# A change to a kernel

A Trainium2 kernel in Tile for eight cores. Each change is traced through the code before it is run; then its result is given, and at the end why.

## The inputs

From the reference program:

~~~python
kernel_name = 'mk_macaron_d1_jaxref_r8_032874'
_drawn_inputs = setup_float32
def setup_float32(seed: int=0):
    np.random.seed(seed)
    _w = jnp.asarray
    def _L0_attn_setup():
        import jax, jax.numpy as jnp
        import numpy as np
        BATCH, SEQ, D_MODEL, N_HEADS, D_HEAD = (2, 256, 256, 16, 128)
        ATTN_SCALE = np.sqrt(D_HEAD).astype(np.float32)
        IGNORE = jnp.float32(-100000.0)
        key = jax.random.key(0)
        ks = jax.random.split(key, 5)
        init = 1.0 / np.sqrt(D_MODEL)
        return {'x': jax.random.normal(ks[0], (BATCH, SEQ, D_MODEL), jnp.float32), 'W_Q': jax.random.normal(ks[1], (N_HEADS, D_MODEL, D_HEAD), jnp.float32) * init, 'W_K': jax.random.normal(ks[2], (N_HEADS, D_MODEL, D_HEAD), jnp.float32) * init, 'W_V': jax.random.normal(ks[3], (N_HEADS, D_MODEL, D_HEAD), jnp.float32) * init, 'W_O': jax.random.normal(ks[4], (N_HEADS, D_HEAD, D_MODEL), jnp.float32) * init, 'b_Q': jnp.zeros((N_HEADS, D_HEAD), jnp.float32), 'b_K': jnp.zeros((N_HEADS, D_HEAD), jnp.float32), 'b_V': jnp.zeros((N_HEADS, D_HEAD), jnp.float32), 'b_O': jnp.zeros((D_MODEL,), jnp.float32)}
    _L0_attn_in = _L0_attn_setup()
    def _L0_ffn_setup():
        import jax, jax.numpy as jnp
        import numpy as np
        H = 256
        E = 8
        TOP_K = 2
        I_MOE = 176
        I_SH = 704
        BS, NT = (2, 64)
        key = jax.random.key(0)
        ks = jax.random.split(key, 7)
        s = lambda d: (1.0 / np.sqrt(d)).astype(np.float32)
        return {'hidden_states': jax.random.normal(ks[0], (BS, NT, H), jnp.float32), 'gate_w': jax.random.normal(ks[1], (E, H), jnp.float32) * s(H), 'w1': jax.random.normal(ks[2], (E, 2 * I_MOE, H), jnp.float32) * s(H), 'w2': jax.random.normal(ks[3], (E, H, I_MOE), jnp.float32) * s(I_MOE), 'shared_gate_up_w': jax.random.normal(ks[4], (2 * I_SH, H), jnp.float32) * s(H), 'shared_down_w': jax.random.normal(ks[5], (H, I_SH), jnp.float32) * s(I_SH), 'shared_gate_w': jax.random.normal(ks[6], (1, H), jnp.float32) * s(H)}
    _L0_ffn_in = _L0_ffn_setup()
    _d = {'L0_attn_x': _L0_attn_in['x'], 'L0_attn_W_Q': _L0_attn_in['W_Q'], 'L0_attn_W_K': _L0_attn_in['W_K'], 'L0_attn_W_V': _L0_attn_in['W_V'], 'L0_attn_W_O': _L0_attn_in['W_O'], 'L0_attn_b_Q': _L0_attn_in['b_Q'], 'L0_attn_b_K': _L0_attn_in['b_K'], 'L0_attn_b_V': _L0_attn_in['b_V'], 'L0_attn_b_O': _L0_attn_in['b_O'], 'L0_ffn_gate_w': _L0_ffn_in['gate_w'], 'L0_ffn_w1': _L0_ffn_in['w1'], 'L0_ffn_w2': _L0_ffn_in['w2'], 'L0_ffn_shared_gate_up_w': _L0_ffn_in['shared_gate_up_w'], 'L0_ffn_shared_down_w': _L0_ffn_in['shared_down_w'], 'L0_ffn_shared_gate_w': _L0_ffn_in['shared_gate_w']}
    _x0 = _d['L0_attn_x']
    _d['L0_attn_x'] = jax.random.normal(jax.random.fold_in(jax.random.key(0), 1), (4, 256, 256), dtype=_x0.dtype)
    del _x0
    return _d
def setup_float32(seed=0):
    import zlib
    import numpy as np
    out = dict(_drawn_inputs(seed))
    spreads = {'L0_attn_b_Q': (0.0, 0.1),
     'L0_attn_b_K': (0.0, 0.1),
     'L0_attn_b_V': (0.0, 0.1),
     'L0_attn_b_O': (0.0, 0.1)}
    factors = {}
    for name, (base, spread) in spreads.items():
        noise = np.random.default_rng([zlib.crc32(name.encode()), seed]).standard_normal(out[name].shape)
        drawn = base * np.exp(spread * noise) if base else spread * noise
        out[name] = jnp.asarray(drawn.astype(out[name].dtype))
    for name, factor in factors.items():
        out[name] = (out[name] * factor).astype(out[name].dtype)
    return out
def setup_inputs():
    return {k: jnp.asarray(v).astype(jnp.bfloat16) for k, v in setup_float32(0).items()}
~~~

## The kernel

This version passes the check below. Lines that stand in the diff are not repeated here, as marked.

~~~python
from concourse import mybir
import concourse.bass as bass
from concourse.libnrt import logical_to_physical_core_id, get_fabric, PhysicalAddress
BF = mybir.dt.bfloat16
F32 = mybir.dt.float32
ALU = mybir.AluOpType
AF = mybir.ActivationFunctionType
AX = mybir.AxisListType
NH = 8
SCALE = 1.0 / (128.0 ** 0.5)
EPS = 1e-5
def input_shard_spec():
    return {
        "L0_attn_x": (("core_a", "core_b"), None, None),
        "L0_attn_W_Q": ("hbm", None, None),
        "L0_attn_W_K": ("hbm", None, None),
        "L0_attn_W_V": ("hbm", None, None),
        "L0_attn_W_O": ("hbm", None, None),
        "L0_attn_b_Q": ("hbm", None),
        "L0_attn_b_K": ("hbm", None),
        "L0_attn_b_V": ("hbm", None),
        "L0_ffn_w1": ("hbm", None, None),
        "L0_ffn_w2": ("hbm", None, None),
        "L0_ffn_shared_down_w": (None, "hbm"),
    }
def phys_of(arm, r):
    return logical_to_physical_core_id(arm.logical - arm.logical % 8 + r) % 8
def mask_between(arm, src, dst):
    a = PhysicalAddress(arm.pa.node_id, arm.pa.rid, src)
    b = PhysicalAddress(arm.pa.node_id, arm.pa.rid, dst)
    return get_fabric().get_dma_mask(arm.pa.rid, int(a.se_id), arm.pa.rid, int(b.se_id))
def kernel(tc, ins, outs):
    nc = tc.nc
    out = outs[0]
    x_in = ins["L0_attn_x"]
    gate_w = ins["L0_ffn_gate_w"]
    gu_w = ins["L0_ffn_shared_gate_up_w"]
    POOL = [mybir.EngineType.Pool]
    with (
        tc.sbuf_pool(name="per", bufs=1) as per,
        tc.sbuf_pool(name="work", bufs=2) as work,
        tc.sbuf_pool(name="small", bufs=4) as small,
        tc.psum_pool(name="ps", bufs=1) as ps,
    ):
        def P(shape, dt, name):
            return per.tile(shape, dt, name=name)
# ... lines 47 to 66 stand in the diff
        sgn = P([88, 4, 256], BF, "sgn")
        sun = P([88, 4, 256], BF, "sun")
        w2n = P([128, 4, 2, 176], BF, "w2n")
        w2c = P([128, 2, 1056], BF, "w2c")
        wq = P([128, NH, 2, 128], BF, "wq")
        wk = P([128, NH, 2, 128], BF, "wk")
        wv = P([128, NH, 2, 128], BF, "wv")
        wo = P([128, NH, 256], BF, "wo")
        bqkv = P([24, 128], BF, "bqkv")
        bo = P([1, 256], BF, "bo")
        nc.sync.dma_start(out=x[:], in_=x_in[0].rearrange("(j p) d -> p j d", p=128))
        w1f = ins["L0_ffn_w1"].rearrange("e i h -> (e i) h").rearrange("(c p) h -> p c h", p=128)
        for g in range(3):
            nc.sync.dma_start(out=w1n[g][:], in_=w1f[:, 4 * g:min(4 * g + 4, 11), :])
        pid = nc.scalar.partition_id()
        par = pid % 2
        nc.scalar.dma_start(out=gwn[8:9, :], in_=ins["L0_ffn_shared_gate_w"][:, :])
        nc.scalar.dma_start(out=gwn[0:4, :], in_=gate_w[bass.ds(par * 4, 4), :])
        nc.scalar.dma_start(out=gwn[4:8, :], in_=gate_w[bass.ds(4 - par * 4, 4), :])
        nc.scalar.dma_start(out=sgn[:], in_=gu_w[bass.ds(par * 352, 352), :].rearrange("(c p) h -> p c h", p=88))
        nc.scalar.dma_start(out=sun[:], in_=gu_w[bass.ds(par * 352 + 704, 352), :].rearrange("(c p) h -> p c h", p=88))
        nc.sync.dma_start(out=w2n[:], in_=ins["L0_ffn_w2"].rearrange("e (p b) i -> p e b i", b=2))
        nc.sync.dma_start(out=w2c[:, :, 704:1056], in_=ins["L0_ffn_shared_down_w"].rearrange("(p b) i -> p b i", b=2))
        nc.sync.dma_start(out=wq[:], in_=ins["L0_attn_W_Q"].rearrange("h (p j) e -> p h j e", j=2))
        nc.sync.dma_start(out=wk[:], in_=ins["L0_attn_W_K"].rearrange("h (p j) e -> p h j e", j=2))
        for i, n in enumerate(("L0_attn_b_Q", "L0_attn_b_K", "L0_attn_b_V")):
            nc.sync.dma_start(out=bqkv[8 * i:8 * i + 8, :], in_=ins[n][:, :])
        nc.sync.dma_start(out=wv[:], in_=ins["L0_attn_W_V"].rearrange("h (p j) e -> p h j e", j=2))
        nc.sync.dma_start(out=wo[:], in_=ins["L0_attn_W_O"].rearrange("h e d -> e h d"))
        nc.sync.dma_start(out=bo[:], in_=ins["L0_attn_b_O"].rearrange("(a d) -> a d", a=1))
        CH = [128] * 8 + [32]
        w1T = P([128, 2, 1408], BF, "w1T")
        sT = P([128, 2, 2, 352], BF, "sT")
        w2T = P([128, 9, 256], BF, "w2T")
# ... lines 101 to 111 stand in the diff
                nc.scalar.copy(out=out_, in_=in_)
# ... lines 113 to 138 stand in the diff
                nc.tensor.transpose(tp[:, j * 16:j * 16 + 9], gwn[:, j::2], ident[0:9, 0:9])
            evac(gwT[:], tp[:, 0:32].rearrange("p (j c) -> p j c", j=2)[:, :, 0:9], "v")
        def prep_w1(g):
            n = 4 if g < 2 else 3
            tp = tp_tile()
            for c in range(n):
                for j in range(2):
                    nc.tensor.transpose(tp[:, j * 512 + c * 128:j * 512 + (c + 1) * 128], w1n[g][:, c, j::2], ident[:])
            for j in range(2):
                evac(w1T[:, j, g * 512:g * 512 + n * 128], tp[:, j * 512:j * 512 + n * 128], "va"[j])
        def prep_s(u):
            src = (sgn, sun)[u]
            tp = tp_tile()
# ... lines 152 to 158 stand in the diff
        def prep_w2(g):
            tp = tp_tile()
            ks = range(4 * g, min(4 * g + 4, 9))
            for n, k in enumerate(ks):
                for b in range(2):
# ... lines 164 to 170 stand in the diff
                nc.tensor.matmul(lg[:, 0:9], lhsT=xT[:, j, t * 128:(t + 1) * 128], rhs=gwT[:, j, :], start=(j == 0), stop=(j == 1))
            l = small.tile([128, 16], F32, name="l", tag="l")
            nc.vector.tensor_copy(out=l[:, 0:9], in_=lg[:, 0:9])
            top = small.tile([128, 8], F32, name="top", tag="top")
            nc.vector.max(out=top[:], in_=l[:, 0:8])
            nh = small.tile([128, 1], F32, name="nh", tag="nh")
            nc.vector.tensor_scalar(out=nh[:], in0=top[:, 0:1], scalar1=top[:, 1:2], scalar2=-0.5, op0=ALU.add, op1=ALU.mult)
            th = small.tile([128, 8], F32, name="th", tag="th")
            nc.scalar.activation(out=th[:, 0:4], in_=l[:, 0:4], func=AF.Tanh, bias=nh[:, 0:1], scale=1.0)
            nc.scalar.activation(out=th[:, 4:5], in_=l[:, 8:9], func=AF.Tanh, scale=0.5)
            mk = small.tile([128, 4], F32, name="mk", tag="mk")
            nc.vector.tensor_scalar(out=mk[:], in0=l[:, 0:4], scalar1=top[:, 1:2], scalar2=None, op0=ALU.is_ge)
            c = small.tile([128, 8], F32, name="c", tag="c")
            nc.vector.scalar_tensor_tensor(out=c[:, 0:4], in0=th[:, 0:4], scalar=1.0, in1=mk[:], op0=ALU.add, op1=ALU.mult)
            nc.vector.tensor_scalar(out=c[:, 4:5], in0=th[:, 4:5], scalar1=1.0, scalar2=None, op0=ALU.add)
            return c
        class FFN:
# ... lines 188 to 225 stand in the diff
                    nc.tensor.matmul(acc[:, 0:256], lhsT=self.hT[0:CH[k], k, :], rhs=w2T[0:CH[k], k, :],
                                     start=(n == 0), stop=(n == 8))
                return acc[:, 0:256].rearrange("t (b p) -> t p b", b=2)
        def nat(ap):
# ... lines 230 to 415 stand in the diff
~~~

## The check

Each version is built for the chip and then run in the instruction-level simulator with its race detector on. The run must end, and the outputs must be finite and agree with the reference within bounds. A version can fail by a data race, a semaphore race, a deadlock, NaN or inf, wrong values, a read of memory that it has not written, or a refusal by the build. The simulator fills memory that was never written with NaN and refuses most reads of bytes that still belong to an earlier tile. Tile gives a tile its slot at its first write; tiles of one tag take their slots in the order in which the code first writes them, while other ready work may be reordered; a deadlock over slots is found when the kernel is built.

## Change 1, to the kernel above

~~~diff
--- before.py
+++ after.py
@@ -47,20 +47,23 @@
         warm = P([128, 2], F32, "warm")
         nc.vector.memset(warm[:], 0.0)
         nc.scalar.activation(out=warm[:, 1:2], in_=warm[:, 0:1], func=AF.Silu)
+        wz = P([128, 512], BF, "wz")
+        nc.vector.memset(wz[:], 0.0)
+        gat = P([128, 8, 2, 256], BF, "gat")
+        hs_ = [P([128, 1152], BF, f"h{t}") for t in range(2)]
         ident = P([128, 128], BF, "ident")
-        cm = [P([128, 4, 128], BF, "cm0"), P([128, 2, 256], BF, "cm1")]
+        cm = P([128, 4, 128], BF, "cm")
         ones = P([1, 128], BF, "ones")
+        mhalf = P([128, 2], F32, "mhalf")
         nc.gpsimd.memset(ident[:], 0.0)
         nc.gpsimd.affine_select(out=ident[:], in_=ident[:], compare_op=ALU.not_equal, fill=1.0,
                                 base=0, pattern=[[-1, 128]], channel_multiplier=1)
-        for t in range(2):
-            K = 128 * (t + 1)
-            nc.gpsimd.memset(cm[t][:], 0.0)
-            nc.gpsimd.affine_select(out=cm[t][:], in_=cm[t][:], compare_op=ALU.is_ge, fill=-1e30,
-                                    base=K - 128, pattern=[[0, 512 // K], [-1, K]], channel_multiplier=1)
-        nc.gpsimd.memset(ones[:], 0.5)
-        mhalf = P([128, 1], F32, "mhalf")
         nc.gpsimd.memset(mhalf[:], -0.5)
+        def late_consts():
+            nc.gpsimd.memset(cm[:], 0.0)
+            nc.gpsimd.affine_select(out=cm[:], in_=cm[:], compare_op=ALU.is_ge, fill=-1e30,
+                                    base=0, pattern=[[0, 4], [-1, 128]], channel_multiplier=1)
+            nc.gpsimd.memset(ones[:], 0.5)
         x = P([128, 2, 256], BF, "x")
         w1n = [P([128, 4, 256], BF, "w1n0"), P([128, 4, 256], BF, "w1n1"), P([128, 3, 256], BF, "w1n2")]
         gwn = P([9, 256], BF, "gwn")
@@ -101,11 +104,7 @@
         gwT = P([128, 2, 9], BF, "gwT")
         bT = P([128, 24], F32, "bT")
         bqs = P([128, 8], F32, "bqs")
-        cnt = [0]
-        def evac(out_, in_, eng=None):
-            if eng is None:
-                eng = "v" if cnt[0] % 2 == 0 else "a"
-                cnt[0] += 1
+        def evac(out_, in_, eng):
             if eng == "v":
                 nc.vector.tensor_copy(out=out_, in_=in_)
             else:
@@ -113,26 +112,39 @@
         def tp_tile():
             return ps.tile([128, 1024], BF, name="tp", tag="tp", bufs=2)
         def mm_tile():
-            return ps.tile([128, 2, 512], F32, name="mm", tag="mm", bufs=2)
+            return ps.tile([128, 512], F32, name="mm", tag="mm", bufs=4)
         def acc_tile():
             return ps.tile([128, 512], F32, name="acc", tag="acc", bufs=2)
-        def ln(src, dst):
-            st = small.tile([128, 6], F32, name="st", tag="st")
-            mv = small.tile([128, 2], F32, name="mv", tag="mv")
-            rs = small.tile([128, 1], F32, name="rs", tag="rs")
-            nc.vector.bn_stats(out=st[:], in_=src)
-            nc.vector.bn_aggr(out=mv[:], in_=st[:])
-            nc.vector.tensor_scalar(out=mv[:, 1:2], in0=mv[:, 1:2], scalar1=EPS, scalar2=None, op0=ALU.add)
-            nc.gpsimd.tensor_tensor(out=rs[:], in0=mv[:, 1:2], in1=mhalf[:], op=ALU.pow)
-            nc.vector.tensor_scalar(out=dst, in0=src, scalar1=mv[:, 0:1], scalar2=rs[:, 0:1],
-                                    op0=ALU.subtract, op1=ALU.mult)
-        def ln_T(src, xT, t):
-            xn = work.tile([128, 256], BF, name="xn", tag="xn")
-            ln(src, xn[:])
-            tp = tp_tile()
-            for j in range(2):
-                nc.tensor.transpose(tp[:, j * 128:(j + 1) * 128], xn[:, j::2], ident[:])
-            evac(xT[:, :, t * 128:(t + 1) * 128], tp[:, 0:256].rearrange("p (j t) -> p j t", j=2), "v")
+        def warm_pe(n):
+            wt = acc_tile()
+            for _ in range(n):
+                nc.tensor.matmul(wt[:], lhsT=wz[:, 0:128], rhs=wz[:], start=True, stop=True)
+        class LN:
+            def __init__(self, srcs, xT, ts):
+                self.srcs, self.xT, self.ts, n = srcs, xT, ts, len(srcs)
+                self.mv = small.tile([128, n, 2], F32, name="mv", tag="mv")
+                self.rs = small.tile([128, n], F32, name="rs", tag="rs")
+            def stats(self):
+                n, mv = len(self.srcs), self.mv
+                for i, src in enumerate(self.srcs):
+                    st = small.tile([128, 6], F32, name="st", tag="st")
+                    nc.vector.bn_stats(out=st[:], in_=src)
+                    nc.vector.bn_aggr(out=mv[:, i, :], in_=st[:])
+                nc.vector.tensor_scalar(out=mv[:, :, 1], in0=mv[:, :, 1], scalar1=EPS, scalar2=None, op0=ALU.add)
+                nc.gpsimd.tensor_tensor(out=self.rs[:], in0=mv[:, :, 1], in1=mhalf[:, 0:n], op=ALU.pow)
+            def apply(self):
+                self.xn = []
+                for i, src in enumerate(self.srcs):
+                    xn = work.tile([128, 256], BF, name="xn", tag="xn", bufs=3)
+                    nc.vector.tensor_scalar(out=xn[:], in0=src, scalar1=self.mv[:, i, 0:1], scalar2=self.rs[:, i:i + 1],
+                                            op0=ALU.subtract, op1=ALU.mult)
+                    self.xn.append(xn)
+            def transpose(self):
+                for xn, t in zip(self.xn, self.ts):
+                    tp = tp_tile()
+                    for j in range(2):
+                        nc.tensor.transpose(tp[:, j * 128:(j + 1) * 128], xn[:, j::2], ident[:])
+                    evac(self.xT[:, :, t * 128:(t + 1) * 128], tp[:, 0:256].rearrange("p (j t) -> p j t", j=2), "v")
         def prep_gate():
             tp = tp_tile()
             for j in range(2):
@@ -152,7 +164,7 @@
             for c in range(4):
                 for j in range(2):
                     nc.tensor.transpose(tp[:, j * 352 + c * 88:j * 352 + (c + 1) * 88], src[:, c, j::2], ident[0:88, 0:88])
-            evac(sT[:, :, u, :], tp[:, 0:704].rearrange("p (j c) -> p j c", j=2), "va"[u])
+            evac(sT[:, :, u, :], tp[:, 0:704].rearrange("p (j c) -> p j c", j=2), "av"[u])
         def pack_w2():
             for e in range(4):
                 nc.gpsimd.tensor_copy(out=w2c[:, :, e * 176:(e + 1) * 176], in_=w2n[:, e, :, :])
@@ -164,7 +176,7 @@
                     nc.tensor.transpose(tp[0:CH[k], n * 256 + b * 128:n * 256 + (b + 1) * 128],
                                         w2c[:, b, k * 128:k * 128 + CH[k]], ident[:])
             m = len(ks)
-            evac(w2T[0:CH[ks[0]], ks[0]:ks[0] + m, :].rearrange("p c d -> p (c d)"), tp[0:CH[ks[0]], 0:m * 256], "vav"[g])
+            evac(w2T[0:CH[ks[0]], ks[0]:ks[0] + m, :].rearrange("p c d -> p (c d)"), tp[0:CH[ks[0]], 0:m * 256], "vaa"[g])
         def gating(xT, t):
             lg = ps.tile([128, 512], F32, name="lg", tag="acc", bufs=2)
             for j in range(2):
@@ -188,38 +200,41 @@
             def __init__(self, xT, t):
                 self.xT, self.t = xT, t
                 self.xt = [xT[:, j, t * 128:(t + 1) * 128] for j in range(2)]
-                self.h = work.tile([128, 1056], BF, name="h", tag="h")
+                self.h = hs_[t]
                 self.hT = work.tile([128, 9, 128], BF, name="hT", tag="hT")
             def gate(self):
                 self.c = gating(self.xT, self.t)
             def up(self, q):
-                mm = mm_tile()
+                mm = [mm_tile() for _ in range(2)]
                 for b in range(2):
                     for j in range(2):
-                        rhs = w1T[:, j, (2 * q + b) * 352:(2 * q + b + 1) * 352] if q < 2 else sT[:, j, b, :]
-                        nc.tensor.matmul(mm[:, b, 0:352], lhsT=self.xt[j], rhs=rhs, start=(j == 0), stop=(j == 1))
-                sg = work.tile([128, 2, 176], BF, name="sg", tag="sg")
-                h, c = self.h, self.c
+                        if q < 2:
+                            rhs = w1T[:, j, :].rearrange("p (e c) -> p e c", c=352)[:, 2 * q:2 * q + 2, b * 176:(b + 1) * 176]
+                            o = mm[b][:, 0:352].rearrange("p (e c) -> p e c", c=176)
+                        else:
+                            rhs, o = sT[:, j, b, :], mm[b][:, 0:352]
+                        nc.tensor.matmul(o, lhsT=self.xt[j], rhs=rhs, start=(j == 0), stop=(j == 1))
+                sg = work.tile([128, 352], BF, name="sg", tag="sg", bufs=3)
+                nc.scalar.activation(out=sg[:], in_=mm[0][:, 0:352], func=AF.Silu)
+                self.sg, self.u = sg, mm[1]
+            def mul(self, q):
+                h, c, sg, u = self.h, self.c, self.sg, self.u
                 if q < 2:
-                    nc.scalar.activation(out=sg[:], in_=mm[:, :, 0:176], func=AF.Silu)
                     for b in range(2):
                         e = 2 * q + b
-                        nc.vector.scalar_tensor_tensor(out=h[:, e * 176:(e + 1) * 176], in0=sg[:, b, :], scalar=c[:, e:e + 1],
-                                                       in1=mm[:, b, 176:352], op0=ALU.mult, op1=ALU.mult)
+                        nc.vector.scalar_tensor_tensor(out=h[:, e * 176:(e + 1) * 176], in0=sg[:, b * 176:(b + 1) * 176],
+                                                       scalar=c[:, e:e + 1], in1=u[:, b * 176:(b + 1) * 176],
+                                                       op0=ALU.mult, op1=ALU.mult)
                 else:
-                    sgf = sg[:].rearrange("p a b -> p (a b)")
-                    nc.scalar.activation(out=sgf, in_=mm[:, 0, 0:352], func=AF.Silu)
-                    nc.vector.scalar_tensor_tensor(out=h[:, 704:1056], in0=sgf, scalar=c[:, 4:5],
-                                                   in1=mm[:, 1, 0:352], op0=ALU.mult, op1=ALU.mult)
-            def tr(self, q):
+                    nc.vector.scalar_tensor_tensor(out=h[:, 704:1056], in0=sg[:], scalar=c[:, 4:5],
+                                                   in1=u[:, 0:352], op0=ALU.mult, op1=ALU.mult)
+            def tr(self, q, eng):
                 ks = (range(0, 2), range(2, 5), range(5, 9))[q]
                 tp = tp_tile()
                 for n, k in enumerate(ks):
-                    nc.tensor.transpose(tp[0:CH[k], n * 128:(n + 1) * 128], self.h[:, k * 128:k * 128 + CH[k]], ident[:])
-                m = 3 if q == 2 else len(ks)
-                evac(self.hT[:, ks[0]:ks[0] + m, :].rearrange("p c d -> p (c d)"), tp[:, 0:m * 128], "vva"[q])
-                if q == 2:
-                    evac(self.hT[0:32, 8, :], tp[0:32, 384:512], "v")
+                    nc.tensor.transpose(tp[:, n * 128:(n + 1) * 128], self.h[:, k * 128:(k + 1) * 128], ident[:])
+                m = len(ks)
+                evac(self.hT[:, ks[0]:ks[0] + m, :].rearrange("p c d -> p (c d)"), tp[:, 0:m * 128], eng)
             def down(self):
                 acc = acc_tile()
                 for n, k in enumerate(range(9)):
@@ -230,186 +245,268 @@
             return ap.rearrange("t (p b) -> t p b", b=2)
         rcv1 = P([128, 2, 256], BF, "rcv1")
         rcv2 = P([128, 2, 256], BF, "rcv2")
-        gat = P([128, 8, 2, 256], BF, "gat")
-        nc.gpsimd.memset(gat[:], 0.0)
         snd = [P([128, 2, 256], BF, f"snd{i}") for i in range(3)]
-        with tc.collective(replica_groups=[list(range(8))], shared_outs=[rcv1[:], rcv2[:], gat[:]], sems=6) as cc:
-            def pair_send(dst, src, sem):
-                for arm in tc.SwitchCoreId(POOL, n=128):
-                    p = phys_of(arm, (arm.logical % 8) ^ 1)
-                    cc.remote_dma(dst, src, remote_sem=sem, pid=p, routing_id=arm.pa.rid,
-                                  dma_engine_mask=mask_between(arm, arm.pa.pnc, p))
-                cc.wait_inc(sem, 16, acquire=[dst])
-            x1 = P([128, 2, 256], F32, "x1")
-            x2 = P([128, 2, 256], F32, "x2")
-            xT0 = P([128, 2, 256], BF, "xT0")
-            xT1 = P([128, 2, 256], BF, "xT1")
-            xT2 = P([128, 2, 256], BF, "xT2")
-            V = P([128, 2, NH, 128], BF, "V")
-            qT = P([128, 2, NH, 128], BF, "qT")
-            kT = P([128, NH, 256], BF, "kT")
-            zT = P([128, 2, NH, 128], BF, "zT")
-            pn = [P([128, NH, 128], BF, "pn0"), P([128, NH, 256], BF, "pn1")]
-            def finish1(t, f):
-                acc = f.down()
-                nc.scalar.activation(out=nat(snd[0][:, t, :]), in_=acc, func=AF.Copy, scale=0.25)
-                pair_send(rcv1[:, t, :], snd[0][:, t, :], cc.sems[t])
-                nc.vector.scalar_tensor_tensor(out=nat(x1[:, t, :]), in0=acc, scalar=0.25, in1=nat(x[:, t, :]),
-                                               op0=ALU.mult, op1=ALU.add)
-                nc.vector.tensor_add(x1[:, t, :], x1[:, t, :], rcv1[:, t, :])
-                ln_T(x1[:, t, :], xT1, t)
+        def send(dst, src, sem):
+            for arm in tc.SwitchCoreId(POOL, n=128):
+                p = phys_of(arm, (arm.logical % 8) ^ 1)
+                cc.remote_dma(dst, src, remote_sem=sem, pid=p, routing_id=arm.pa.rid,
+                              dma_engine_mask=mask_between(arm, arm.pa.pnc, p))
+        x1 = P([128, 2, 256], F32, "x1")
+        x2 = P([128, 2, 256], F32, "x2")
+        xT0 = P([128, 2, 256], BF, "xT0")
+        xT1 = P([128, 2, 256], BF, "xT1")
+        xT2 = P([128, 2, 256], BF, "xT2")
+        V = P([128, 2, NH, 128], BF, "V")
+        qT = P([128, 2, NH, 128], BF, "qT")
+        kT = P([128, NH, 256], BF, "kT")
+        zT = P([128, 2, NH, 128], BF, "zT")
+        def proj_qk(t, g):
+            ts = slice(t * 128, (t + 1) * 128)
+            mm = [mm_tile() for _ in range(2)]
+            for i, w in enumerate((wq, wk)):
+                for hh in range(4):
+                    for j in range(2):
+                        nc.tensor.matmul(mm[i][:, hh * 128:(hh + 1) * 128], lhsT=w[:, 4 * g + hh, j, :],
+                                         rhs=xT1[:, j, ts], start=(j == 0), stop=(j == 1))
+            nc.vector.scalar_tensor_tensor(
+                out=qT[:, t, 4 * g:4 * g + 4, :], in0=mm[0][:].rearrange("p (h q) -> p h q", h=4), scalar=SCALE,
+                in1=bqs[:, 4 * g:4 * g + 4].unsqueeze(2).to_broadcast([128, 4, 128]), op0=ALU.mult, op1=ALU.add)
+            nc.scalar.copy(out=kT[:, 4 * g:4 * g + 4, ts], in_=mm[1][:].rearrange("p (h k) -> p h k", h=4))
+        def proj_v(t, eng):
+            ts = slice(t * 128, (t + 1) * 128)
+            for hf in range(2):
+                mm = mm_tile()
+                for j in range(2):
+                    nc.tensor.matmul(mm[:].rearrange("p (h e) -> p h e", h=4), lhsT=xT1[:, j, ts],
+                                     rhs=wv[:, hf * 4:(hf + 1) * 4, j, :], start=(j == 0), stop=(j == 1))
+                evac(V[:, t, 4 * hf:4 * hf + 4, :].rearrange("p h e -> p (h e)"), mm[:], eng[hf])
+        class Heads:
+            def __init__(self, t, hs):
+                self.t, self.hs, self.K = t, list(hs), 128 * (t + 1)
+            def scores(self):
+                t, hs, K, n = self.t, self.hs, self.K, len(self.hs)
+                mm = mm_tile()
+                self.s = s = mm[:].rearrange("p (h k) -> p h k", k=K)
+                for i, h in enumerate(hs):
+                    nc.tensor.matmul(s[:, i, :], lhsT=qT[:, t, h, :], rhs=kT[:, h, 0:K], start=True, stop=False)
+                    nc.tensor.matmul(s[:, i, K - 128:K], lhsT=ident[:], rhs=cm[:, 0, :], start=False, stop=True)
+                self.nm = small.tile([128, 4], F32, name="nm", tag="nm")
+                nc.vector.tensor_reduce(out=self.nm[:, 0:n], in_=s, axis=AX.X, op=ALU.max, negate=True)
+            def exps(self):
+                n = len(self.hs)
+                self.sm = small.tile([128, 4], F32, name="sm", tag="sm")
+                self.p = work.tile([128, n, self.K], BF, name="p", tag="p", bufs=4)
+                for i in range(n):
+                    nc.scalar.activation(out=self.p[:, i, :], in_=self.s[:, i, :], func=AF.Exp, bias=self.nm[:, i:i + 1],
+                                         accum_out=self.sm[:, i:i + 1])
+            def norm(self):
+                n = len(self.hs)
+                rc = small.tile([128, 4], F32, name="rc", tag="rc")
+                nc.vector.reciprocal(out=rc[:, 0:n], in_=self.sm[:, 0:n])
+                for i in range(n):
+                    nc.vector.tensor_scalar(out=self.p[:, i, :], in0=self.p[:, i, :], scalar1=rc[:, i:i + 1], scalar2=None,
+                                            op0=ALU.mult)
+            def transpose(self, eng):
+                n, nk = len(self.hs), self.t + 1
+                tp = tp_tile()
+                for i in range(n):
+                    for k in range(nk):
+                        a = (i * nk + k) * 128
+                        nc.tensor.transpose(tp[:, a:a + 128], self.p[:, i, k * 128:(k + 1) * 128], ident[:])
+                self.pT = work.tile([128, n * nk, 128], BF, name="pT", tag="pT", bufs=3)
+                evac(self.pT[:].rearrange("p a q -> p (a q)"), tp[:, 0:n * nk * 128], eng)
+            def av(self, z):
+                nk = self.t + 1
+                for i, h in enumerate(self.hs):
+                    for k in range(nk):
+                        nc.tensor.matmul(z[:, (h % 4) * 128:(h % 4 + 1) * 128], lhsT=V[:, k, h, :], rhs=self.pT[:, i * nk + k, :],
+                                         start=(k == 0), stop=(k == nk - 1))
+        def zevac(t, z, g):
+            nc.vector.tensor_tensor(
+                out=zT[:, t, 4 * g:4 * g + 4, :], in0=z[:].rearrange("p (h q) -> p h q", h=4),
+                in1=bT[:, 16 + 4 * g:20 + 4 * g].unsqueeze(2).to_broadcast([128, 4, 128]), op=ALU.add)
+        def outproj(t):
+            acc = acc_tile()
+            nc.tensor.matmul(acc[:, 0:256], lhsT=ones[:], rhs=bo[:], start=True, stop=False)
+            for h in range(NH):
+                nc.tensor.matmul(acc[:, 0:256], lhsT=zT[:, t, h, :], rhs=wo[:, h, :], start=False, stop=(h == NH - 1))
+            nc.scalar.copy(out=snd[1][:, t, :], in_=acc[:, 0:256])
+            send(rcv2[:, t, :], snd[1][:, t, :], cc.sems[2 + t])
+            nc.vector.tensor_add(x2[:, t, :], acc[:, 0:256], x1[:, t, :])
+        def recv2(t):
+            cc.wait_inc(cc.sems[2 + t], 16, acquire=[rcv2[:, t, :]])
+            nc.vector.tensor_add(x2[:, t, :], x2[:, t, :], rcv2[:, t, :])
+        def finish1(t, f):
+            acc = f.down()
+            nc.scalar.activation(out=nat(snd[0][:, t, :]), in_=acc, func=AF.Copy, scale=0.25)
+            send(rcv1[:, t, :], snd[0][:, t, :], cc.sems[t])
+            nc.vector.scalar_tensor_tensor(out=nat(x1[:, t, :]), in0=acc, scalar=0.25, in1=nat(x[:, t, :]),
+                                           op0=ALU.mult, op1=ALU.add)
+        def recv1(t):
+            cc.wait_inc(cc.sems[t], 16, acquire=[rcv1[:, t, :]])
+            nc.vector.tensor_add(x1[:, t, :], x1[:, t, :], rcv1[:, t, :])
+        def finish3(t, f):
+            acc = f.down()
+            nc.vector.scalar_tensor_tensor(out=nat(snd[2][:, t, :]), in0=acc, scalar=0.25, in1=nat(xh[:, t, :]),
+                                           op0=ALU.mult, op1=ALU.add)
+            for arm in tc.SwitchCoreId(POOL, n=128):
+                me = arm.logical % 8
+                p0 = phys_of(arm, 0)
+                cc.remote_dma(gat[:, me, t, :], snd[2][:, t, :], remote_sem=cc.sems[4 + t], pid=p0, routing_id=arm.pa.rid,
+                              dma_engine_mask=mask_between(arm, arm.pa.pnc, p0))
+        def recv3(t):
+            for arm in tc.SwitchCoreId(POOL, n=128):
+                p0 = phys_of(arm, 0)
+                if arm.logical % 8 == 0:
+                    tot = sum(bin(mask_between(arm, phys_of(arm, r), p0)).count("1") for r in range(8))
+                    cc.wait_inc(cc.sems[4 + t], tot, acquire=[gat[:, :, t, :]])
+            g = gat[:, :, t, :].rearrange("p (b two) d -> p two b d", two=2)
+            nc.vector.tensor_add(res[:, t, :, :], g[:, 0], g[:, 1])
+            nc.sync.dma_start(out=out.rearrange("b (j p) d -> j p b d", p=128)[t], in_=res[:, t, :, :])
+        xh = P([128, 2, 256], F32, "xh")
+        res = P([128, 2, 4, 256], BF, "res")
+        with (
+            tc.manual_schedule(),
+            tc.collective(replica_groups=[list(range(8))], shared_outs=[rcv1[:], rcv2[:], gat[:]], sems=6) as cc,
+        ):
+            warm_pe(7)
             for t in range(2):
-                ln_T(x[:, t, :], xT0, t)
+                nc.vector.memset(hs_[t][:, 1056:1152], 0.0)
+            nc.vector.memset(gat[:], 0.0)
+            lx = LN([x[:, 0, :], x[:, 1, :]], xT0, (0, 1))
+            lx.stats()
+            prep_w1(0)
+            lx.apply()
+            lx.transpose()
+            late_consts()
+            pack_w2()
             prep_gate()
             f = [FFN(xT0, t) for t in range(2)]
-            prep_w1(0)
+            prep_w1(1)
             f[0].gate()
             f[1].gate()
-            prep_w1(1)
-            for t in range(2):
-                f[t].up(0)
+            f[0].up(0)
             prep_w1(2)
-            for t in range(2):
-                f[t].tr(0)
-                f[t].up(1)
+            f[0].mul(0)
+            f[0].up(1)
             prep_s(0)
+            f[0].mul(1)
             prep_s(1)
-            f[0].tr(1)
             f[0].up(2)
-            pack_w2()
+            f[0].tr(0, "a")
+            f[0].mul(2)
+            f[0].tr(1, "v")
             for g in range(3):
                 prep_w2(g)
-            f[0].tr(2)
+            f[1].up(0)
+            f[0].tr(2, "v")
+            f[1].mul(0)
             finish1(0, f[0])
-            f[1].tr(1)
+            f[1].up(1)
+            f[1].mul(1)
+            f[1].tr(0, "a")
             f[1].up(2)
-            f[1].tr(2)
+            recv1(0)
+            l0 = LN([x1[:, 0, :]], xT1, (0,))
+            l0.stats()
+            f[1].mul(2)
+            l0.apply()
+            f[1].tr(1, "a")
+            l0.transpose()
+            f[1].tr(2, "a")
+            tpb = tp_tile()
+            nc.tensor.transpose(tpb[:, 0:24], bqkv[:], ident[0:24, 0:24])
+            nc.vector.tensor_copy(out=bT[:], in_=tpb[:, 0:24])
+            nc.vector.tensor_scalar(out=bqs[:], in0=bT[:, 0:8], scalar1=SCALE, scalar2=None, op0=ALU.mult)
             finish1(1, f[1])
-            tp = tp_tile()
-            nc.tensor.transpose(tp[:, 0:24], bqkv[:], ident[0:24, 0:24])
-            nc.vector.tensor_copy(out=bT[:], in_=tp[:, 0:24])
-            nc.vector.tensor_scalar(out=bqs[:], in0=bT[:, 0:8], scalar1=SCALE, scalar2=None, op0=ALU.mult)
-            def qkv(t):
-                ts = slice(t * 128, (t + 1) * 128)
-                for g in range(2):
-                    mm = mm_tile()
-                    for i, w in enumerate((wq, wk)):
-                        for hh in range(4):
-                            for j in range(2):
-                                nc.tensor.matmul(mm[:, i, hh * 128:(hh + 1) * 128], lhsT=w[:, 4 * g + hh, j, :],
-                                                 rhs=xT1[:, j, ts], start=(j == 0), stop=(j == 1))
-                    nc.vector.scalar_tensor_tensor(
-                        out=qT[:, t, 4 * g:4 * g + 4, :], in0=mm[:, 0, :].rearrange("p (h q) -> p h q", h=4), scalar=SCALE,
-                        in1=bqs[:, 4 * g:4 * g + 4].unsqueeze(2).to_broadcast([128, 4, 128]), op0=ALU.mult, op1=ALU.add)
-                    for hh in range(4):
-                        h = 4 * g + hh
-                        nc.scalar.activation(out=kT[:, h, ts], in_=mm[:, 1, hh * 128:(hh + 1) * 128], func=AF.Identity,
-                                             bias=bT[:, 8 + h:9 + h])
-                mm = mm_tile()
-                for hf in range(2):
-                    for j in range(2):
-                        nc.tensor.matmul(mm[:, hf, :].rearrange("p (h e) -> p h e", h=4), lhsT=xT1[:, j, ts],
-                                         rhs=wv[:, hf * 4:(hf + 1) * 4, j, :], start=(j == 0), stop=(j == 1))
-                    evac(V[:, t, 4 * hf:4 * hf + 4, :].rearrange("p h e -> p (h e)"), mm[:, hf, :], "va"[hf])
-            def scores(t, mm, bank, hs):
-                n, K = len(hs), 128 * (t + 1)
-                s = mm[:, bank, :].rearrange("p (h k) -> p h k", k=K)
-                nc.tensor.matmul(s, lhsT=ident[:], rhs=cm[t][:], start=True, stop=False)
-                for i, h in enumerate(hs):
-                    nc.tensor.matmul(s[:, i, :], lhsT=qT[:, t, h, :], rhs=kT[:, h, 0:K], start=False, stop=(i == n - 1))
-                nm = small.tile([128, 4], F32, name="nm", tag="nm")
-                sm = small.tile([128, 4], F32, name="sm", tag="sm")
-                rc = small.tile([128, 4], F32, name="rc", tag="rc")
-                nc.vector.tensor_reduce(out=nm[:, 0:n], in_=s, axis=AX.X, op=ALU.max, negate=True)
-                p = work.tile([128, n, K], BF, name="p", tag=f"p{t}")
-                for i, h in enumerate(hs):
-                    nc.scalar.activation(out=p[:, i, :], in_=s[:, i, :], func=AF.Exp, bias=nm[:, i:i + 1], accum_out=sm[:, i:i + 1])
-                nc.vector.reciprocal(out=rc[:, 0:n], in_=sm[:, 0:n])
-                for i, h in enumerate(hs):
-                    nc.gpsimd.tensor_scalar(out=pn[t][:, h, :], in0=p[:, i, :], scalar1=rc[:, i:i + 1], scalar2=None, op0=ALU.mult)
-            def av(t, z, zi, hs):
-                n, nk = len(hs), t + 1
-                tp = tp_tile()
-                for i, h in enumerate(hs):
-                    for k in range(nk):
-                        nc.tensor.transpose(tp[:, (i * nk + k) * 128:(i * nk + k + 1) * 128], pn[t][:, h, k * 128:(k + 1) * 128], ident[:])
-                pT = work.tile([128, n * nk, 128], BF, name="pT", tag="pT")
-                nc.vector.tensor_copy(out=pT[:].rearrange("p a q -> p (a q)"), in_=tp[:, 0:n * nk * 128])
-                for i, h in enumerate(hs):
-                    for k in range(nk):
-                        nc.tensor.matmul(z[:, (zi + i) * 128:(zi + i + 1) * 128], lhsT=V[:, k, h, :], rhs=pT[:, i * nk + k, :],
-                                         start=(k == 0), stop=(k == nk - 1))
-            def zevac(t, z, g):
-                nc.vector.tensor_tensor(
-                    out=zT[:, t, 4 * g:4 * g + 4, :], in0=z[:].rearrange("p (h q) -> p h q", h=4),
-                    in1=bT[:, 16 + 4 * g:20 + 4 * g].unsqueeze(2).to_broadcast([128, 4, 128]), op=ALU.add)
-            def finish2(t):
-                acc = acc_tile()
-                nc.tensor.matmul(acc[:, 0:256], lhsT=ones[:], rhs=bo[:], start=True, stop=False)
-                for h in range(NH):
-                    nc.tensor.matmul(acc[:, 0:256], lhsT=zT[:, t, h, :], rhs=wo[:, h, :], start=False, stop=(h == NH - 1))
-                nc.scalar.activation(out=snd[1][:, t, :], in_=acc[:, 0:256], func=AF.Copy)
-                pair_send(rcv2[:, t, :], snd[1][:, t, :], cc.sems[2 + t])
-                nc.vector.tensor_add(x2[:, t, :], acc[:, 0:256], x1[:, t, :])
-                nc.vector.tensor_add(x2[:, t, :], x2[:, t, :], rcv2[:, t, :])
-                ln_T(x2[:, t, :], xT2, t)
-            G = [range(4), range(4, 8)]
-            qkv(0)
-            mm = mm_tile()
-            for g in range(2):
-                scores(0, mm, g, G[g])
-            qkv(1)
-            for g in range(2):
-                z = acc_tile()
-                av(0, z, 0, G[g])
-                zevac(0, z, g)
-            mm = mm_tile()
-            scores(1, mm, 0, (0, 1))
-            scores(1, mm, 1, (2, 3))
-            finish2(0)
-            z = acc_tile()
-            av(1, z, 0, (0, 1))
-            mm = mm_tile()
-            scores(1, mm, 0, (4, 5))
-            av(1, z, 2, (2, 3))
-            zevac(1, z, 0)
-            scores(1, mm, 1, (6, 7))
-            z = acc_tile()
-            av(1, z, 0, (4, 5))
+            nc.scalar.activation(out=warm[:, 1:2], in_=warm[:, 0:1], func=AF.Exp)
+            A = [Heads(0, range(4)), Heads(0, range(4, 8))]
+            B = [Heads(1, range(2 * i, 2 * i + 2)) for i in range(4)]
+            proj_qk(0, 0)
+            recv1(1)
+            l1 = LN([x1[:, 1, :]], xT1, (1,))
+            l1.stats()
+            proj_qk(0, 1)
+            l1.apply()
+            A[0].scores()
+            A[0].exps()
+            l1.transpose()
+            A[1].scores()
+            proj_v(0, "aa")
+            A[1].exps()
+            A[0].norm()
+            proj_qk(1, 0)
+            A[0].transpose("v")
+            A[1].norm()
+            proj_qk(1, 1)
+            z0 = acc_tile()
+            A[0].av(z0)
+            A[1].transpose("v")
+            zevac(0, z0, 0)
+            B[0].scores()
+            z1 = acc_tile()
+            A[1].av(z1)
+            B[0].exps()
+            zevac(0, z1, 1)
+            B[1].scores()
+            proj_v(1, "aa")
+            outproj(0)
+            B[1].exps()
+            B[2].scores()
+            B[0].norm()
+            B[0].transpose("v")
+            recv2(0)
+            l0 = LN([x2[:, 0, :]], xT2, (0,))
+            l0.stats()
+            B[1].norm()
+            B[2].exps()
+            z0 = acc_tile()
+            B[0].av(z0)
+            B[3].scores()
+            B[1].transpose("v")
+            B[3].exps()
+            nc.scalar.activation(out=warm[:, 1:2], in_=warm[:, 0:1], func=AF.Silu)
+            B[1].av(z0)
+            l0.apply()
+            zevac(1, z0, 0)
+            B[2].norm()
+            B[2].transpose("a")
+            z1 = acc_tile()
+            B[2].av(z1)
+            l0.transpose()
+            B[3].norm()
+            B[3].transpose("a")
             f = [FFN(xT2, t) for t in range(2)]
             f[0].gate()
+            B[3].av(z1)
+            zevac(1, z1, 1)
+            outproj(1)
             f[0].up(0)
-            av(1, z, 2, (6, 7))
-            zevac(1, z, 1)
+            f[0].mul(0)
             f[0].up(1)
-            finish2(1)
-            f[0].tr(0)
+            f[0].mul(1)
+            f[0].tr(0, "a")
             f[0].up(2)
-            f[0].tr(1)
-            f[0].tr(2)
-            def finish3(t, f):
-                acc = f.down()
-                xh = work.tile([128, 256], F32, name="xh", tag="xh")
-                nc.gpsimd.tensor_scalar(out=xh[:], in0=x2[:, t, :], scalar1=0.5, scalar2=None, op0=ALU.mult)
-                nc.vector.scalar_tensor_tensor(out=nat(snd[2][:, t, :]), in0=acc, scalar=0.25, in1=nat(xh[:]),
-                                               op0=ALU.mult, op1=ALU.add)
-                for arm in tc.SwitchCoreId(POOL, n=128):
-                    me = arm.logical % 8
-                    p0 = phys_of(arm, 0)
-                    cc.remote_dma(gat[:, me, t, :], snd[2][:, t, :], remote_sem=cc.sems[4 + t], pid=p0, routing_id=arm.pa.rid,
-                                  dma_engine_mask=mask_between(arm, arm.pa.pnc, p0))
-                    if me == 0:
-                        tot = sum(bin(mask_between(arm, phys_of(arm, r), p0)).count("1") for r in range(8))
-                        cc.wait_inc(cc.sems[4 + t], tot, acquire=[gat[:, :, t, :]])
+            recv2(1)
+            l1 = LN([x2[:, 1, :]], xT2, (1,))
+            l1.stats()
+            f[0].mul(2)
+            f[0].tr(1, "a")
+            l1.apply()
+            l1.transpose()
+            f[0].tr(2, "a")
+            f[1].gate()
+            f[1].up(0)
+            nc.gpsimd.tensor_scalar(out=xh[:], in0=x2[:], scalar1=0.5, scalar2=None, op0=ALU.mult)
             finish3(0, f[0])
-            f[1].gate()
-            for q in range(3):
-                f[1].up(q)
-            for q in range(3):
-                f[1].tr(q)
+            f[1].mul(0)
+            f[1].up(1)
+            f[1].mul(1)
+            f[1].tr(0, "a")
+            f[1].up(2)
+            f[1].mul(2)
+            f[1].tr(1, "a")
+            f[1].tr(2, "v")
+            recv3(0)
             finish3(1, f[1])
-            res = P([128, 2, 4, 256], BF, "res")
-            for t in range(2):
-                g = gat[:, :, t, :].rearrange("p (b two) d -> p two b d", two=2)
-                nc.vector.tensor_add(res[:, t, :, :], g[:, 0], g[:, 1])
-                nc.sync.dma_start(out=out.rearrange("b (j p) d -> j p b d", p=128)[t], in_=res[:, t, :, :])
+            recv3(1)
~~~

### Trace

1. The hunks in order.
 - Constants: adds `wz` and `mhalf [128,2]`, one `cm`, `late_consts`; hoists `gat` and new persistent `hs_` (1152 wide).
 - `evac` takes an explicit engine.
 - PSUM tags: `mm` becomes one bank with bufs=4; `tp` 2 and `acc` 2 stay. `warm_pe` is new; `LN` is split into stats, apply and transpose.
 - `prep_s` and `prep_w2`: evacuation engines.
 - FFN: `up`/`mul` split, `sg` bufs=3, padded `tr`.
 - Body: helpers hoisted, `tc.manual_schedule()` added, `pair_send` split into `send` and `recv`, `Heads` with tags `p` (4) and `pT` (3), k bias dropped, `gat` memset moved, `xh` persistent, `res` hoisted.

2. PSUM space. `mm` is 512 fp32, one 2 KiB bank, four slots; `tp` is 1024 bf16, one bank, two slots; `acc` two. The sum is 8 banks, exactly the file. Closed. In SBUF the pads and `wz` are small against the removed `pn`, `cm1` and rotating `h`.

3. Can an `mm` slot wait on a reader written later? `f[0].up(0)` takes slots 1 and 2, released by Silu and `mul(0)`; `up(1)` takes 3 and 4; `up(2)` reuses 1 and 2 after `f[0].mul(0)`. For `f[1]`, `up(2)` precedes `mul(2)` with no `mm` request between. In the middle, `A[1].scores()` holds one while `proj_v(0, "aa")` uses two that it evacuates itself. `B[1].scores()` is held across `proj_v(1)`: three at most. `B[2]` and `B[3]` overlap: two. Last, `f[1].up(2)` follows `mul(1)`. Each displaced tile has its last reader earlier in the text, so no cycle arises.

4. `acc` order: `wt`, two `lg`, `finish1` twice, `z0`, `z1`, `outproj(0)`, `z0`, `z1`, `lg`, `outproj(1)`. The tight spot is `f[0].gate()` while the second `z1` is open between `B[2].av(z1)` and `B[3].av(z1)`. `zevac(1, z0, 0)` already stands before `B[2].av`, so `lg` has a slot. `outproj(1)` follows `zevac(1, z1, 1)`. Closed.

5. SBUF tags. `p`: A0, A1, B0, B1 fill four; B2 needs A0, last read in `A[0].transpose("v")`, which is earlier. `pT`: B1 needs A0's, read by `A[0].av(z0)`, earlier; B3 needs B0's, read by `B[0].av`, earlier. `sm` for B2 needs `A[0].norm()`, earlier. `xn` with three slots never has more than two live. No slot deadlock.

6. FFN indices. For q=0, `w1T` columns 0..703 come from `prep_w1(0)` and `prep_w1(1)`, both before `f[0].up(0)`. For q=1, 704..1407 need `prep_w1(2)`, placed before `up(1)`. `b*176` picks the gate half into `mm[0]` and the up half into `mm[1]`. `mul` has one PSUM input (`u`) and one SBUF input (`sg`), legal for VectorE. `tr(0)` reads h 0..255 after `mul(0)`; `tr(1)` reads 256..639 after `mul(1)`; `tr(2)` reads 640..1151, whose end 1056..1151 is zeroed by `nc.vector.memset(hs_[t][:, 1056:1152], 0.0)`. Four transposes fill 512 of 1024 columns. Good.

7. Is the attention the same function? Dropping the k bias adds, per query, a constant to every key's score, which softmax removes. In `scores`, each head is `start=True` over K columns, then the mask accumulates onto the last 128 with `start=False`. The next head's `start=True` clears the whole bank's written-bits, but the PSUM page of the Trainium skill says that bits and not data are cleared, and the earlier head is complete. For K=256 the first 128 keys are wholly visible to queries 128..255, so masking only the last block is right. `cm[:, 0, :]` keeps p−k≥0. Values hold.

8. LN: `mv[:, :, 1]` is [128,n], `mhalf[:, 0:n]` and `rs` match; GpSimd touches only SBUF. `xh` is computed from both halves of `x2` after `recv2(1)`, before `finish3(0)`. `late_consts` writes `cm` and `ones` before `scores` and `outproj`. All are written before read.

9. Do the split waits hang or mix? Each t has its own semaphore: 0,1 for `rcv1`, 2,3 for `rcv2`, 4,5 for `gat`. `recv1(0)` waits for 16 from the partner's `finish1(0)`, which needs nothing from this core's later code. `recv3(0)` on core 0 waits for every core's `finish3(0)`; those need `recv2(1)`, fed by `outproj(1)` before it. It precedes `finish3(1)`, on which no t=0 send depends. No hang, and no semaphore is shared by two streams.

10. The `gat` memset. Before, `nc.gpsimd.memset(gat[:], 0.0)` stood ahead of `with tc.collective(... shared_outs=[rcv1[:], rcv2[:], gat[:]] ...)`, so entry came after it. Now `nc.vector.memset(gat[:], 0.0)` stands inside the block, after `warm_pe(7)`. On core 0 these bytes are also written by all eight cores through `cc.remote_dma(gat[:, me, t, :], ...)`. What orders core 0's memset before core 2's write?

11. Candidate orders. Core 2 exchanges only with `(arm.logical % 8) ^ 1`, core 3, through semaphores 0..3. Nothing printed passes from core 0 to core 2 after the memset. `wait_inc(cc.sems[4 + t], tot, acquire=...)` orders the arrivals before core 0's read, not the memset before the arrivals. Program order on core 0's VectorE says nothing to core 2's DMA, since the engines run apart and meet only through semaphores, as the overview page of the Trainium skill states. The one remaining edge is the collective's readiness handshake for `shared_outs`. If it is raised at entry, it precedes the memset and does not cover it.

12. Cores 0 and 1: core 1's send is ordered behind core 0's `finish1`, whose Vector work follows the memset, so that pair is indirectly ordered. Cores 2 to 7 have no such path. In time the memset runs far earlier than any `finish3`, so values would be right; a detector that works from ordering edges would still report the pair. The implementation of the handshake is not printed, and one raised later than entry would cover the memset.

13. Weighing. Slots, indices, numerics and semaphores close. The riskiest access is the local `gat` memset inside the collective against remote writes from cores 2..7; no printed line orders them, where the old placement did. The forecast is a data race on `gat`, with real doubt left by the unseen handshake.

Verdict before the run: it fails with a data race (chance of passing: 45 in 100).

### Result

The version failed with a data race.

~~~text
concourse.bass_interp.WorkerRaceCondition: Worker process crashed during simulation: 1 (exit code 1)
Worker 1 raised bass_rust.RaceCondition: Multi-core race on gat_111: prior op issued by core 0, current op issued by core 3 (detected on core 0)
WRITE(gat_111) without proper synchronization with prior op WRITE(gat_111) which is core 0 DVE instruction #5, but this WRITE is only synchronized with core 0 DVE instructions through #0.
Prior Instruction I-196 : DVE Memset wait:S[DMAHOSTGEN0_88]>=16 out=[dt.uint32@gat_111_set:[[2048, 128], [1, 2048]]] mode=Const constant=0  update:S[DVE_88]++1 layer=timed_kernel
Current Instruction I-1445 :  PL RemoteDMAHostgenTriggerAnt wait:S[monotonic_255]>=R[Pool_monotonic_255_cnt] out=[dt.bfloat16@gat_111_set+1536:[[4096, 128], [1, 256]]] in=[dt.bfloat16@snd2_169_set:[[512, 128], [1, 256]]] local_sem_update=SyncUpdate(sync_type='semaphore', id=120, ant_name='DMAHOSTGEN1_88', update_mode='sem-add-imm', update_value=16, update_reg=None) dma_engine_masks=[65535] alu_ops=[0] n_srcs=[1] n_dsts=[1] dst_core_ids=[4] dst_routing_ids=[0] dst_write_sems=[105] dst_write_sem_names=['collective_4_88'] src_core_ids=[256] src_read_sems=[256] src_read_sem_names=['']  layer=timed [cut]
Prior Instruction Traceback:
File "kernel.py", line 375, in kernel
nc.vector.memset(gat[:], 0.0)
Current Instruction Traceback:
File "kernel.py", line 501, in kernel
finish3(0, f[0])
File "kernel.py", line 355, in finish3
cc.remote_dma(gat[:, me, t, :], snd[2][:, t, :], remote_sem=cc.sems[4 + t], pid=p0, routing_id=arm.pa.rid,
~~~

## Trying a fix

Steps 10 to 13 found it: I-196, core 0's `nc.vector.memset(gat[:], 0.0)` as DVE #5, against core 3's `finish3(0, ...)` send, whose offset 1536 is 3*512, t=0. A repair must put the clear before collective entry; only unsent cores need its zeros, yet every core runs it.

~~~diff
--- before.py
+++ after.py
@@ -51,4 +51,5 @@
         nc.vector.memset(wz[:], 0.0)
         gat = P([128, 8, 2, 256], BF, "gat")
+        nc.vector.memset(gat[:], 0.0)
         hs_ = [P([128, 1152], BF, f"h{t}") for t in range(2)]
         ident = P([128, 128], BF, "ident")
@@ -373,5 +374,4 @@
             for t in range(2):
                 nc.vector.memset(hs_[t][:, 1056:1152], 0.0)
-            nc.vector.memset(gat[:], 0.0)
             lx = LN([x[:, 0, :], x[:, 1, :]], xT0, (0, 1))
             lx.stats()
~~~

The clear now precedes the entry that shares `gat`, as in the passing version, so the readiness exchange should cover it; it stays on VectorE, and no slot or byte is added. The remaining risk is a fault hidden behind the first: `recv3(0)` now reads the t=0 slices while t=1 slices may arrive, interleaved but disjoint, and the end of the run was never checked. Those risks look small. Chance of passing: 86 in 100.

The patched version passed the check.

The run confirms that clearing `gat` before the block ends the race, and that no second fault lay behind it, the early `recv3(0)` read included; the patched version was not run on a chip. The patch cures the fault by adding the missing order. It keeps the clear on VectorE and moves it ahead of `warm_pe(7)` and of the `hs_` pad memsets, out of the block. The word "must" in the try is too strict: a signal from core 0 to each writer, raised after the clear and awaited before that writer's send, would also supply the order. No other printed local write touches a shared buffer, so no further place needs mending.

## Why change 1 failed

The deciding rule, read from the message and the two placements, is that a peer's write is ordered after a local write of the shared buffer made before the block, and not after one made inside it that no later signal to that peer follows. Before the change the Pool memset ahead of the block had that protection.

On a chip no harm is shown: the memset stands near the start, and no printed line shows the write overtaking it. Only the checker objects.

The trace in hindsight. The forecast was right, and for the real cause. Steps 10 to 12 decided it.

Step 3 has one false remark, without effect on the verdict: it says that `B[2]` and `B[3]` overlap in `mm`, but `B[2].exps()`, the last reader of that tile, stands before `B[3].scores()`. The order in step 4 is right as far as it goes; it stops before the last `lg` and the two `acc` tiles of `finish3`, which displace tiles already read.

Step 11 left the readiness handshake open and step 12 allowed that it might come later than entry; the message settles that it does not cover the memset. Step 2 rested on a skipped SBUF sum, which the patched version bears out.

To carry over. When a change adds or moves a local write of a buffer listed in `shared_outs` inside the collective block, check which edge orders each remote writer after it; here the pairwise exchange covers only the partner.
